# A change to a kernel

A Trainium2 kernel in raw Bass. Each change is traced through the code before it is run; then its result is given, and at the end why.

## The inputs

The reference program's inputs, by name, type and shape:

~~~text
x: float32 [4, 512, 512]
ctx_512: float32 [4, 512, 128]
L0_xattn_q_norm_w: float32 [512]
L0_xattn_k_norm_w: float32 [128]
L0_xattn_w_out: float32 [512, 512]
L0_ffn_W_router: float32 [512, 8]
L0_ffn_W_gate: float32 [512, 1376]
L0_ffn_W_up: float32 [512, 1376]
L0_ffn_W_down: float32 [1376, 512]
L0_ffn_sA_gate: float32 [512, 8]
L0_ffn_sB_gate: float32 [8, 1376]
L0_ffn_sA_up: float32 [512, 8]
L0_ffn_sB_up: float32 [8, 1376]
L0_ffn_sA_down: float32 [1376, 8]
L0_ffn_sB_down: float32 [8, 512]
L0_ffn_A_gate: float32 [8, 512, 8]
L0_ffn_B_gate: float32 [8, 8, 1376]
L0_ffn_A_up: float32 [8, 512, 8]
L0_ffn_B_up: float32 [8, 8, 1376]
L0_ffn_A_down: float32 [8, 1376, 8]
L0_ffn_B_down: float32 [8, 8, 512]
L0_ffn_expert_bias: float32 [8]
L1_xattn_W_k: float32 [128, 128]
L1_xattn_b_k: float32 [128]
L1_xattn_ln_gamma: float32 [512]
L1_xattn_ln_beta: float32 [512]
L1_ffn_router_w: float32 [64, 512]
L1_ffn_w_gate: float32 [64, 512, 192]
L1_ffn_w_up: float32 [64, 512, 192]
L1_ffn_w_down: float32 [64, 192, 512]
~~~

## The kernel

This version passes the check below. Parts that the changes do not touch are left out, as marked.

~~~python
import concourse.bass as bass
from concourse import mybir
F32 = mybir.dt.float32
F32R = mybir.dt.float32r
BF16 = mybir.dt.bfloat16
U32 = mybir.dt.uint32
ALU = mybir.AluOpType
ACT = mybir.ActivationFunctionType
AX = mybir.AxisListType.X
P = 128
B, T, C = 4, 512, 512
NT = T // P
KC = C // P
H, G = 16, 4
HPG = H // G
# ... lines 16 to 21 left out
NF = -(-DFF // P)
# ... lines 23 to 27 left out
E1, K1, F1, CAP = 64, 8, 192, 128
FH = F1 // 2
NTOK = B * T
ROWS = NTOK + P
HROW = C + E1
ABSENT = -3.0e38
EPS_LN, EPS_RMS, EPS_SIM = 1e-5, 1e-5, 1e-6
class Chain:
    def __init__(self, engine, sem, per, base=0):
        self.engine, self.sem, self.per, self.base, self.n = engine, sem, per, base, 0
# ... lines 38 to 47 left out
    def end(self):
        assert self.n == self.per, (self.sem, self.n, self.per)
def build(nc, x, ctx_in, w, out, hx):
# ... lines 51 to 56 left out
        t = nc.alloc_sbuf_tensor_at(name, shape, dt, offset=place["at"])
# ... lines 58 to 62 left out
    PS = nc.alloc_psum_tensor("PS", [P, 8 * 512], F32)
    def bank(i, a=0, b=512, parts=P):
        return PS[0:parts, i * 512 + a:i * 512 + b]
    projected = PS[:, 0:2 * 512].rearrange("p (t c) -> p t c", t=NT)[:, :, 0:PJ]
    ident = sb("ident", [P, P])
    identb = sb("identb", [P, P], BF16)
    mask_qk = sb("mask_qk", [P, P], BF16)
    mask_kq = sb("mask_kq", [P, P], BF16)
    zrow = sb("zrow", [1, 512], BF16)
    dummy = sb("dummy", [P, 1])
    revt = sb("revt", [E1, T])
    KEYS = [sb(f"KEYS{i}", [E1, CAP + T]) for i in range(2)]
# ... lines 75 to 96 left out
    rw = sb("rw", [P, KC, E1])
    X = sb("X", [P, NT, C])
    XIN = sb("XIN", [P, NT, C])
# ... lines 100 to 106 left out
    XN = sb("XN", [P, NT, C])
# ... lines 108 to 118 left out
    HN = sb("HN", [P, NT, HROW])
    KS = sb("KS", [P, NT, P])
    QS = [sb(f"QS{n}", [P, NT, P]) for n in range(HPG)]
    KST = sb("KST", [P, T], F32R)
    QST = [sb(f"QST{n}", [P, T], F32R) for n in range(HPG)]
# ... lines 124 to 157 left out
    XTF = sb("XTF", [P, KC, T])
# ... lines 159 to 161 left out
    MK = sb("MK", [P, NT, E1])
# ... lines 163 to 179 left out
    def cols(g, width, at=0, n=None):
# ... lines 181 to 201 left out
    S = {n: sem(n) for n in names}
# ... lines 203 to 214 left out
    def list_round(dve, n, c):
        step = Chain(dve, S["list_dve"], 6, n * 6)
        for h in range(2):
            src, dst = KEYS[h], KEYS[1 - h]
# ... lines 219 to 224 left out
    MAX_UNITS = [(3, 0, 2, 0, 512), (3, 2, 2, 1024, 512), (2, 0, 2, 0, 512), (2, 2, 2, 1024, 512),
                 (1, 0, 4, 0, 256), (0, 0, 4, 1024, 128)]
    PROB_UNITS = [(0, n, 1) for n in range(HPG)] + [(1, n, 1) for n in range(HPG)] + [(2, 0, 2), (2, 2, 2), (3, 0, 4)]
    FIRST_STACKS = ((0, 4), (1, 6), (2, 7), (3, 4), (4, 6))
    ACT_STACKS, DVE_STACKS = 5 + 3 * (G - 1), 2 * (G - 1)
    MU, PU = len(MAX_UNITS), len(PROB_UNITS)
    with nc.Block() as block:
        @block.sync
        def _(sp):
            def load_batch(b):
# ... lines 235 to 237 left out
                sp.dma_start(XIN[:, :, :], rows(x_rows, NT)).then_inc(S["x_loaded"], 16)
            load_batch(0)
            for dst, src in ((cq, w["cos_q"]), (sq, w["sin_q"]), (ck, w["cos_k"]), (sk, w["sin_k"])):
                sp.dma_start(dst[:, :, :], src).then_inc(tables_loaded, 16)
            for dst, src, n in ((wq_bc, w["wq"], C), (wkn_bc, w["wkn"], CKV)):
                sp.dma_start(dst[:, :], bcast(src, n)).then_inc(tables_loaded, 16)
            for dst, src in CONSTANTS:
                sp.dma_start(dst[(slice(None),) * len(src.shape)], src).then_inc(setup_loaded, 16)
            sp.dma_start(bk_col[:, :], w["bk"].rearrange("(p a) -> p a", a=1)).then_inc(setup_loaded, 16)
            for dst, src, n in ((gam, w["gamma"], T), (bet, w["beta"], T), (ebias, w["ebias"], E0)):
                sp.dma_start(dst[:, :], bcast(src, n)).then_inc(setup_loaded, 16)
            sp.wait_ge(setup_dve, 1)
            sp.dma_start(hx[NTOK:ROWS, :], ZR[:, :]).then_inc(S["hx_stored"], 16)
            sp.dma_start(out[NTOK:ROWS, :], ZR[:, 0:C]).then_inc(S["out_stored"], 16)
            with sp.Fori(0, B) as b:
                sp.wait_ge(S["v_ready"], 1 + G * (b + 1))
                alone(sp, "sp")
                sp.wait_ge(S["x1_ready"], 1 + NT * (b + 1))
# ... lines 256 to 259 left out
                sp.dma_start(revt[:, :], w["revt"][:, bass.ds(b * T, T)]).then_inc(S["rev_loaded"], 16)
                def load_w(f, slot):
# ... lines 262 to 266 left out
                    sp.dma_start(WRAW[slot][:, :], w["ffn"][bass.ds(f * P, P), :]).then_inc(w_loaded[slot], 16)
# ... lines 268 to 271 left out
                sp.wait_ge(S["key_ready"], 1 + b + 1)
                alone(sp, "sp")
                sp.dma_start(rows(hx[bass.ds(b * T, T), :], NT), HN[:, :, :]).then_inc(S["hx_stored"], 16)
                sp.dma_start(rows(out[bass.ds(b * T, T), :], NT), X[:, :, :]).then_inc(S["out_stored"], 16)
            sp.wait_ge(S["hx_stored"], 16 * (B + 1))
            sp.wait_ge(S["out_stored"], 16 * (B + 1))
        @block.gpsimd
        def _(pool):
# ... lines 280 to 284 left out
            def front_power(fb, n):
                pool.wait_ge(S["f_in"], 1 + 2 * fb + n)
# ... lines 287 to 291 left out
            def front_q(fb, t):
                pool.wait_ge(S["qab_ready"], 1 + NT * fb + t + 1)
                if not isinstance(t, int):
                    alone(pool, "pool")
                pool.tensor_tensor(QR[:, row(t), :], QA.unsqueeze(1), QB.unsqueeze(1), ALU.add).then_inc(S["q_ready"], 1)
            gstep = Chain(pool, S["g_pool"], POOL_G)
            def stacks(gi, g):
                gstep.base, gstep.n = gi * POOL_G, 0
                pool.wait_ge(S["stack_T"], 1 + 5 * gi)
                kin = KR[:, :, cols(g, HD)].unsqueeze(2).broadcast_to([P, NT, 2, HD])
# ... lines 302 to 306 left out
                for n in range(HPG):
                    qin = QR[:, :, cols(g, P, n * HD, HD)].unsqueeze(2).broadcast_to([P, NT, 2, HD])
# ... lines 309 to 313 left out
            def values(gi, g):
# ... lines 315 to 317 left out
                pool.tensor_copy(diagonal, CTX[:, :, cols(g, HD)].unsqueeze(2).broadcast_to(
                    [P, NT, HPG, HD])).then_inc(S["v_ready"], 1)
            def first_group(fb):
                pool.wait_ge(S["q_ready"], 1 + NT * (fb + 1))
                pool.wait_ge(S["k_ready"], 1 + fb + 1)
                stacks(fb * G, 0)
                values(fb * G, 0)
# ... lines 325 to 329 left out
            with pool.Fori(0, B) as b:
# ... lines 331 to 351 left out
                def hidden(f, slot):
                    pool.wait_ge(S["hid_ready"], 1 + b * NF + f + 1)
                    pool.wait_ge(S["dn_ps"], 1 + b * NF + f - 1)
                    hid_split(slot)
                def hid_split(slot):
                    alone(pool, "pool")
                    pool.tensor_copy(HH[slot][:, :], HID[:, :]).then_inc(S["hh_ready"], 1)
                def hidden_tail(f, slot):
                    pool.wait_ge(S["hh_ready"], 1 + b * NF + f + 1)
                    pool.tensor_tensor(HL[slot][:, :], HID[:, :], HH[slot][:, :], ALU.subtract).then_inc(S["hl_ready"], 1)
# ... lines 362 to 383 left out
        def _(act):
            act.wait_ge(setup_loaded, SETUP_LOADED)
            for dst, src in ((woH, wo_raw), (acH, ac_raw), (sel, sel_raw)):
                act.activation(dst[:, :, :], src[:, :, :], ACT.Copy).then_inc(setup_act, 1)
            act.activation(bdH[:, :], bd_raw[:, :], ACT.Copy).then_inc(setup_act, 1)
            def first_group(fb):
                act.wait_ge(S["ctxT_ps"], 1 + fb + 1)
                act.activation(XN[:, 3, :], bank(5), ACT.Copy).then_inc(S["ctxT_sb"], 1)
                for item, bk in FIRST_STACKS:
                    if item == 3:
                        act.wait_ge(S["kvT_ps"], 1 + fb + 1)
                        act.activation(KVT[:, :], bank(5), ACT.Identity, bias=bk_col[:, 0:1]).then_inc(S["kv_act"], 1)
                    act.wait_ge(S["stack_T"], 1 + 5 * G * fb + item + 1)
                    act.activation(([KST] + QST)[item][:, :], bank(bk), ACT.Copy).then_inc(S["stack_sb_a"], 1)
                act.wait_ge(S["kv_ps"], 1 + fb + 1)
                act.activation(KV[:, :, :], bank(7).rearrange("p (t d) -> p t d", t=NT),
                               ACT.Copy).then_inc(S["kv_row"], 1)
            first_group(0)
            with act.Fori(0, B) as b:
                def stacks(gi):
                    for item, dst in ((0, KST), (1, QST[0]), (3, QST[2])):
                        act.wait_ge(S["stack_T"], 1 + 5 * gi + item + 1)
                        act.activation(dst[:, :], bank(item), ACT.Copy).then_inc(S["stack_sb_a"], 1)
                def probabilities(gi):
                    for u, (j, n0, nh) in enumerate(PROB_UNITS):
                        act.wait_ge(S["st_ps"], 1 + PU * gi + u + 1)
                        act.activation(PTj(j)[:, n0:n0 + nh, :], bank(4 + u % 2, 0, nh * (NT - j) * P).rearrange(
                            "p (n q) -> p n q", n=nh), ACT.Exp).then_inc(S["pt_ready"], 1)
                def unload(gi):
# ... lines 413 to 415 left out
                    act.activation(SUMS[hi, :], PS[hi, 6 * 512:7 * 512], ACT.Copy).then_inc(S["sums_sb"], 1)
                    act.activation(SUMS[lo, :], PS[lo, 7 * 512:8 * 512], ACT.Copy).then_inc(S["sums_sb"], 1)
                    act.wait_ge(S["o_ready"], 1 + gi)
                    act.activation(UN[lo, :], PS[lo, 6 * 512:7 * 512], ACT.Copy).then_inc(S["out_sb"], 1)
                    act.activation(UN[hi, :], PS[hi, 7 * 512:8 * 512], ACT.Copy).then_inc(S["out_sb"], 1)
                with act.Fori(0, G - 1) as g:
                    probabilities(b * G + g)
                    stacks(b * G + g + 1)
                    unload(b * G + g)
                probabilities(b * G + G - 1)
# ... lines 426 to 432 stand in the diff
                                   ACT.Copy).then_inc(S["xT_hi"], 1)
                act.wait_ge(S["pj_ps"], 1 + 2 * (b + 1))
                act.activation(r8[0][:, :, :], projected[:, :, 0:E0], ACT.Exp, scale=-1.0).then_inc(S["sig_ready"], 1)
                N0, N1 = NF // 2 + 1, NF // 2
                def wg_hi(f, slot, loads):
                    act.wait_ge(w_loaded[slot], 16 * loads)
                    act.activation(WHI[slot][:, 0:WD], WRAW[slot][:, 0:WD], ACT.Copy).then_inc(S["wg_hi"], 1)
                def wd_hi(slot):
                    act.activation(WHI[slot][:, WD:WCOLS], WRAW[slot][:, WD:WCOLS], ACT.Copy).then_inc(S["wd_hi"], 1)
# ... lines 442 to 445 left out
                def chunk(f, slot, next_loads):
                    if next_loads is not None:
                        act.wait_ge(S["up_ps"], 1 + b * NF + f)
                        wg_hi(f + 1, 1 - slot, next_loads)
                    if not (isinstance(f, int) and f < 2):
                        act.wait_ge(S["dn_ps"], 1 + b * NF + f - 1)
                    wd_hi(slot)
                    silu(f)
                wg_hi(0, 0, b * N0 + 1)
                for h in range(2):
                    act.wait_ge(S["lx_ps"], 1 + 2 * b + h + 1)
                    act.activation(LXH[:, h, :], bank(6 + h, parts=LR), ACT.Copy).then_inc(S["lx_hi"], 1)
                act.wait_ge(S["wxT_ps"], 1 + b + 1)
                act.activation(WXT[:, :], bank(3, parts=LR), ACT.Copy).then_inc(S["wxT_sb"], 1)
                chunk(0, 0, b * N1 + 1)
                with act.Fori(0, NF // 2 - 1) as i:
                    for d in (1, 2):
                        chunk(2 * i + d, d % 2, (b * N0 + i + 2) if d == 1 else (b * N1 + i + 2))
                chunk(NF - 2, 1, (b + 1) * N0)
# ... lines 465 to 470 stand in the diff
                                   ACT.Copy).then_inc(S["xT3_sb"], 1)
                act.wait_ge(S["o1_ps"], 1 + b + 1)
                act.activation(OT1[:, :], bank(4), ACT.Copy, scale=float(C) ** -0.5).then_inc(S["o1_sb"], 1)
# ... lines 474 to 478 left out
                for t in range(NT):
                    act.wait_ge(S["xT4_ps"], 1 + NT * b + t + 1)
                    act.activation(XTF[:, :, t * P:(t + 1) * P], bank(4 + t).rearrange("p (k q) -> p k q", k=KC),
                                   ACT.Copy).then_inc(S["xT4_sb"], 1)
# ... lines 483 to 486 left out
        def _(dve):
# ... lines 488 to 490 left out
            def sig(instruction, name, value):
                instruction.then_inc(S[name], 1)
                dve.wait_ge(S[name], 1 + value)
            def front_norms(fb):
                fstep.base, fstep.n = fb * KSTEPS["f_dve"], 0
                dve.wait_ge(S["ctx_loaded"], 16 * (fb + 1))
                dve.wait_ge(S["x_loaded"], 16 * (fb + 1))
                alone(dve, "dve")
                for i in range(2 * NT):
                    ins = dve.bn_stats(FST6[:, i, :], CTX[:, i, :] if i < NT else XIN[:, i - NT, :])
                    if i < 2 * NT - 1:
                        ins.then_inc(S["f_dve"], 1)
                        fstep.n += 1
                    else:
                        fstep(ins)
                for i in range(2 * NT):
                    alone(dve, "dve")
                    ins = dve.bn_aggr(FMV[:, i, :], FST6[:, i, :])
                    if i < 2 * NT - 1:
                        ins.then_inc(S["f_dve"], 1)
                        fstep.n += 1
                    else:
                        fstep(ins)
                fstep(dve.tensor_tensor(fscale[:, :], FMV[:, 0:NT, 0], FMV[:, 0:NT, 0], ALU.mult))
                fstep(dve.tensor_tensor(fscale[:, :], fscale[:, :], FMV[:, 0:NT, 1], ALU.add))
# ... lines 516 to 521 stand in the diff
                sig(dve.tensor_scalar(fvar2[:, :], fscale[:, :], EPS_RMS, None, ALU.add), "f_in", 2 * fb + 2)
                dve.wait_ge(S["f_out"], 1 + 2 * fb + 2)
                fstep(dve.tensor_tensor(fscale[:, :], finv[:, NT:2 * NT], fms[:, :], ALU.mult))
            def rotary(xm, qa, qb, tab_c, tab_s, last):
# ... lines 526 to 528 left out
                last(dve.tensor_tensor(hv(qb, ROT, HD), hv(xm, 0, ROT), hv(tab_s, ROT, HD), ALU.mult))
            def front_q(fb, t):
                if isinstance(t, int):
                    xt, sc, mn, tc, ts = XIN[:, t, :], fscale[:, t:t + 1], FMV[:, NT + t, 0:1], cosw[:, t, :], sinw[:, t, :]
                else:
                    xt, sc, mn = (XIN[:, bass.ds(t, 1), :].rearrange("p t c -> p (t c)"), fscale[:, bass.ds(t, 1)],
                                  FMV[:, bass.ds(NT + t, 1), 0])
                    tc, ts = (tab[:, bass.ds(t, 1), :].rearrange("p t c -> p (t c)") for tab in (cosw, sinw))
                dve.wait_ge(S["q_ready"], 1 + NT * fb + t)
                fstep(dve.tensor_scalar(XW, xt, mn, sc, ALU.subtract, ALU.mult))
                rotary(XW, QA, QB, tc, ts, lambda ins: sig(ins, "qab_ready", NT * fb + t + 1))
            def front_k(fb):
                dve.wait_ge(S["q_ready"], 1 + NT * (fb + 1))
                flat = lambda ap: ap.rearrange("p t c -> p (t c)")
                fstep(dve.tensor_tensor(XW.rearrange("p (t c) -> p t c", t=NT), CTX[:, :, :],
                                        finv[:, 0:NT].unsqueeze(2).broadcast_to([P, NT, CKV]), ALU.mult))
                rotary(XW, QA, QB, flat(cosk[:, :, :]), flat(sink[:, :, :]), fstep)
                sig(dve.tensor_tensor(flat(KR[:, :, :]), QA, QB, ALU.add), "k_ready", fb + 1)
            setup = Chain(dve, setup_dve, None)
            setup(dve.memset(ZR[:, :], 0.0))
            setup(dve.memset(zrow[:, :], 0.0))
            setup(dve.memset(mhalf[:, :], -0.5))
            setup(dve.memset(V8[:, :, :], 0.0))
            for n in range(HPG):
                c0 = n * P + (n * HD + P // 2) % P
                setup(dve.memset(V8[:, :, c0:c0 + HD], 1.0))
# ... lines 555 to 560 stand in the diff
                                                     (cosk, sink, wkn_bc, ck, sk, G)):
                    def heads(ap, a, b):
                        return ap.rearrange("p (h d) -> p h d", h=nh)[:, :, a:b]
                    def table(ap, a, b):
                        return ap[:, t, a:b].unsqueeze(1).broadcast_to([P, nh, b - a])
# ... lines 566 to 580 left out
            with dve.Fori(0, B) as b:
# ... lines 582 to 585 left out
                def stats(tile, make, name):
                    for t in range(NT + 1):
                        if t < NT:
                            make(t)
                        if t > 0:
                            dve.wait_ge(S[name], 1 + NT * b + t)
                            n = step.post(dve.bn_stats(ST6[:, t - 1, :], tile(t - 1)))
                    step.need(n)
                    alone(dve, "dve")
                    for t in range(NT):
                        n = step.post(dve.bn_aggr(MV[:, t, :], ST6[:, t, :]))
                    step.need(n)
# ... lines 598 to 605 stand in the diff
                        dve.tensor_scalar(dst[:, t, 0:C], X[:, t, :], MV[:, t, 0:1], sm[1][:, t:t + 1],
                                          ALU.subtract, ALU.mult).then_inc(S[ready], 1)
                    dve.wait_ge(S[ready], 1 + NT * (b + 1))
                step(dve.memset(NM2[:, :], 0.0))
                alone(dve, "dve")
                def maxima(gi):
                    for i, (t, n0, nh, at, width) in enumerate(MAX_UNITS):
                        dve.wait_ge(S["s_ps"], 1 + MU * gi + i + 1)
                        src = PS[:, at:at + nh * width].rearrange("p (n k) -> p n k", n=nh)[:, :, 0:(t + 1) * P]
                        dve.tensor_reduce(NM[:, t * HPG + n0:t * HPG + n0 + nh], src, AX, ALU.max,
                                          negate=True).then_inc(S["s_max"], 1)
                    dve.wait_ge(S["s_max"], 1 + MU * (gi + 1))
                    dve.wait_ge(S["mt_ps"], 1 + gi)
                    gstep(dve.tensor_copy(NM2[:, 0:16].bitcast(F32R), NM[:, :]))
                    sig(dve.tensor_tensor(NM2[:, 32:48], NM[:, :], NM2[:, 0:16], ALU.subtract), "nm_ready", gi + 1)
                    dve.wait_ge(S["mt_ps"], 1 + gi + 1)
                    sig(dve.tensor_tensor(RM[:, :].rearrange("p (t q) -> p t q", t=NT),
                                          bank(3, 0, P).unsqueeze(1).broadcast_to([P, NT, P]), blockmask[:, :, :],
                                          ALU.mult), "rm_ready", gi + 1)
                def normalise(gi, g):
# ... lines 626 to 631 left out
                    sig(dve.tensor_copy(RDB[:, :, :], RD[:, :].unsqueeze(2).broadcast_to([P, NT * HPG, HD])),
# ... lines 633 to 637 left out
                    sig(dve.tensor_tensor(OT[:, row(g), :], bank(1).unsqueeze(1), UN[:, :].unsqueeze(1), ALU.mult),
# ... lines 639 to 642 left out
                with dve.Fori(0, G - 1) as g:
# ... lines 644 to 646 left out
                    for i, (item, bk, dst) in enumerate(((2, 2, QST[1]), (4, 5, QST[3]))):
                        dve.wait_ge(S["stack_T"], 1 + 5 * (gi + 1) + item + 1)
                        sig(dve.tensor_copy(dst[:, :], bank(bk)), "stack_sb_d", DVE_STACKS * b + 2 * g + i + 1)
                    maxima(gi + 1)
                    normalise(gi, g)
                gstep.end()
                gstep.base, gstep.n = (b * G + G - 1) * DVE_G + 1, 0
                normalise(b * G + G - 1, G - 1)
# ... lines 655 to 665 stand in the diff
                    sig(dve.tensor_tensor(XTL[:, :, sl], bank(4 + t).rearrange("p (k q) -> p k q", k=KC),
                                          XTH[:, :, sl], ALU.subtract), "xT_lo", NT * b + t + 1)
                n = step.post(dve.memset(WX[:, :, 0:R0], 1.0 / R0))
                dve.wait_ge(S["sig_ready"], 1 + b + 1)
                step(dve.tensor_scalar(r8[1][:, :, :], r8[0][:, :, :], 1.0, None, ALU.add))
                step(dve.reciprocal(r8[0][:, :, :], r8[1][:, :, :]))
                step(dve.tensor_tensor(r8[1][:, :, :], r8[0][:, :, :],
                                       ebias[:, :].unsqueeze(1).broadcast_to([P, NT, E0]), ALU.add))
# ... lines 674 to 684 left out
                step(dve.tensor_reduce(sm[2][:, :], r8[2][:, :, :], AX, ALU.add))
                step(dve.tensor_scalar(sm[3][:, :], sm[2][:, :], 1e-8, float(R0), ALU.add, ALU.mult))
                step(dve.reciprocal(sm[2][:, :], sm[3][:, :]))
                step(dve.tensor_tensor(r8[3][:, :, :], r8[2][:, :, :],
                                       sm[2][:, :].unsqueeze(2).broadcast_to([P, NT, E0]), ALU.mult))
                step(dve.tensor_copy(WX[:, :, R0:LR].rearrange("p t (e r) -> p t e r", e=E0),
                                     r8[3][:, :, :].unsqueeze(3).broadcast_to([P, NT, E0, R0])))
                sig(dve.tensor_tensor(LG[:, :, :, :], projected[:, :, E0:PJ].rearrange("p t (h r) -> p t h r", h=2),
                                      WX[:, :, :].unsqueeze(2).broadcast_to([P, NT, 2, LR]), ALU.mult),
                    "lg_ready", b + 1)
                def w_rest(n, slot, a, z, hi, lo):
# ... lines 696 to 705 stand in the diff
                    sig(dve.tensor_tensor(HID[:, :], SIL[:, :], bank(1), ALU.mult), "hid_ready", b * NF + f + 1)
                w_rest(0, 0, 0, WD, "wg_hi", "wg_lo")
                for h in range(2):
                    dve.wait_ge(S["lx_hi"], 1 + 2 * b + h + 1)
# ... lines 710 to 717 stand in the diff
                    for d in (1, 2):
                        chunk(2 * i + d, d % 2)
                        list_round(dve, (NF // 2 - 1) * 2 * b + 2 * i + d - 1, 2 * i + d - 1)
# ... lines 721 to 723 left out
                chunk(NF - 2, 1)
# ... lines 725 to 727 left out
                chunk(NF - 1, 0, last=True)
                dve.wait_ge(S["ha_ps"], 1 + b + 1)
                dve.wait_ge(S["wxT_sb"], 1 + b + 1)
# ... lines 731 to 740 stand in the diff
                for t in range(NT):
                    scaled[t] = step.post(dve.scalar_tensor_tensor(
                        out=Y[:, t, :], in0=bank(t), scalar=MV[:, t, 0:1], in1=gam[:, :],
                        op0=ALU.subtract, op1=ALU.mult))
                inverse_root()
                for t in range(NT + 1):
                    if t < NT:
                        step.need(scaled[t])
                        shifted[t] = step.post(dve.scalar_tensor_tensor(
                            out=Y[:, t, :], in0=Y[:, t, :], scalar=sm[1][:, t:t + 1], in1=bet[:, :],
                            op0=ALU.mult, op1=ALU.add))
# ... lines 752 to 755 left out
                dve.wait_ge(S["e_ready"], 1 + NT * (b + 1))
                step(dve.reciprocal(sm[2][:, :], ssum[:, :]))
                def x3(t):
                    dve.scalar_tensor_tensor(out=X[:, t, :], in0=Y[:, t, :], scalar=sm[2][:, t:t + 1],
                                             in1=X[:, t, :], op0=ALU.mult, op1=ALU.add).then_inc(S["x3_ready"], 1)
# ... lines 761 to 767 stand in the diff
                dve.wait_ge(S["lgt_exp"], 1 + b + 1)
                step(dve.tensor_reduce(sm[2][:, :], SC[:, :, :], AX, ALU.add))
                step(dve.reciprocal(sm[3][:, :], sm[2][:, :]))
                step(dve.tensor_tensor(SC[:, :, :], SC[:, :, :], sm[3][:, :].unsqueeze(2).broadcast_to([P, NT, E1]),
# ... lines 772 to 780 left out
                sig(dve.tensor_scalar(MK[:, :, :], SR[:, :, :], 0.0, None, ALU.is_lt), "mk_ready", b + 1)
                step(dve.tensor_tensor(SR[:, :, :], MK[:, :, :], SC[:, :, :], ALU.mult))
                step(dve.tensor_reduce(sm[2][:, :], SR[:, :, :], AX, ALU.add))
                step(dve.tensor_scalar(sm[3][:, :], sm[2][:, :], 1e-20, None, ALU.add))
                step(dve.reciprocal(sm[2][:, :], sm[3][:, :]))
                step(dve.tensor_tensor(HN[:, :, C:HROW], SR[:, :, :],
# ... lines 787 to 793 stand in the diff
        def _(pe):
            def three(dst, a, b_, first, last, **kw):
                pe.matmul(dst, a[0], b_[0], start=first, stop=False, **kw)
                pe.matmul(dst, a[0], b_[1], start=False, stop=False, **kw)
                return pe.matmul(dst, a[1], b_[0], start=False, stop=last, **kw)
            def stack_T(gi, items):
                for item, bk in items:
                    pe.wait_ge(S["stack_ready"], 1 + 5 * gi + item + 1)
# ... lines 802 to 807 stand in the diff
                    mm = pe.transpose(bank(5, t * P, (t + 1) * P), CTX[:, t, :], ident[:, :])
                mm.then_inc(S["ctxT_ps"], 1)
                if o1_read is not None:
                    pe.wait_ge(S["o1_sb"], o1_read)
                stack_T(fb * G, FIRST_STACKS[0:3])
                pe.wait_ge(S["ctxT_sb"], 1 + fb + 1)
                ctxT = XN[:, 3, :]
                pe.matmul(bank(5), wk[:, :], ctxT, start=True, stop=True).then_inc(S["kvT_ps"], 1)
                for i in (3, 4):
                    pe.wait_ge(S["stack_sb_a"], 1 + ACT_STACKS * fb + i - 2)
                    stack_T(fb * G, FIRST_STACKS[i:i + 1])
                pe.wait_ge(S["stack_sb_a"], 1 + ACT_STACKS * fb + 3)
                pe.wait_ge(S["kv_act"], 1 + fb + 1)
                for t in range(NT):
                    mm = pe.transpose(bank(7, t * P, (t + 1) * P), KVT[:, t * P:(t + 1) * P], ident[:, :])
# ... lines 823 to 846 stand in the diff
                    if "scores" in parts:
                        pe.wait_ge(S["pt_ready"], 1 + PU * gi + max(u - 1, 0))
                        masks((4 + u % 2) * 512, nh, n_q, 0, mask_kq)
                    for n in range(nh):
                        at = (4 + u % 2) * 512 + n * n_q
                        if "scores" in parts:
                            pe.matmul(PS[:, at:at + n_q], KST[:, j * P:(j + 1) * P], QST[n0 + n][:, j * P:T],
                                      start=False, stop=False, skip_group_check=True)
                        if "maxima" in parts:
                            mm = pe.matmul(PS[:, at:at + n_q], sel[:, n0 + n, :], RM[:, j * P:T], start=False,
                                           stop=True, skip_group_check=True)
                    if "maxima" in parts:
                        mm.then_inc(S["st_ps"], 1)
                def times_v(gi, *units):
                    for u in units:
                        j, n0, nh = PROB_UNITS[u]
# ... lines 863 to 868 left out
                        for n in range(n0, n0 + nh):
                            mm = pe.matmul(bank(6 + n // 2, j * P, T), V8[:, j, n * P:(n + 1) * P], PTj(j)[:, n, :],
                                           start=(j == 0 and n % 2 == 0), stop=(j == NT - 1), skip_group_check=True)
                        if u == PU - 1:
                            mm.then_inc(S["pv_ps"], 1)
                def divisors(gi, part):
                    if part == "sums":
                        pe.wait_ge(S["sums_sb"], 1 + 2 * (gi + 1))
                        for t in range(NT):
                            mm = pe.transpose(bank(0, t * P, (t + 1) * P), SUMS[:, t * P:(t + 1) * P], ident[:, :])
                        mm.then_inc(S["sums_T"], 1)
                    else:
                        pe.wait_ge(S["sums_inv"], 1 + gi + 1)
                        for t in range(NT):
                            mm = pe.matmul(bank(1, t * P, (t + 1) * P), RDB[:, t * HPG:(t + 1) * HPG, :].rearrange(
                                "p n d -> p (n d)"), ident[:, :], start=True, stop=True)
# ... lines 885 to 893 left out
                def group(gi, g, following):
# ... lines 895 to 915 left out
                    if following:
                        pe.wait_ge(S["stack_sb_a"], 1 + ACT_STACKS * b + 5 + 3 * (g + 1))
                        pe.wait_ge(S["stack_sb_d"], 1 + DVE_STACKS * b + 2 * (g + 1))
                        max_unit(gi + 1, 0)
                        max_unit(gi + 1, 1)
                        times_v(gi, 5)
                        max_unit(gi + 1, 2)
                        times_v(gi, 6)
                        max_unit(gi + 1, 3)
                        times_v(gi, 7)
                        max_unit(gi + 1, 4)
                        times_v(gi, 8)
                        max_unit(gi + 1, 5)
# ... lines 929 to 932 left out
                    else:
                        times_v(gi, 5, 6, 7, 8, 9, 10)
                        divisors(gi, "sums")
# ... lines 936 to 945 stand in the diff
                alone(pe, "pe")
                with pe.Fori(0, G - 1) as g:
                    group(b * G + g, g, True)
                group(b * G + G - 1, G - 1, False)
                for k0, k1 in ((0, KC - 1), (KC - 1, KC)):
# ... lines 951 to 954 left out
                    else:
                        pe.wait_ge(S["oT_last_lo"], 1 + b + 1)
# ... lines 957 to 964 stand in the diff
                    pe.wait_ge(S["xn_ready"], 1 + NT * b + t + 1)
                    for k in range(KC):
                        mm = pe.transpose(bank(4 + t, k * P, (k + 1) * P), XN[:, t, k * P:(k + 1) * P], ident[:, :])
# ... lines 968 to 976 left out
                def gate_up(f, slot):
                    hi, lo = WHI[slot], WLO[slot]
                    pe.wait_ge(S["wg_lo"], 1 + b * NF + f + 1)
                    for h, (bk, free, done) in enumerate(((0, "sil_ready", "gate_ps"), (1, "hid_ready", "up_ps"))):
                        pe.wait_ge(S[free], 1 + b * NF + f)
                        for k in range(KC):
                            c0 = k * 2 * P + h * P
                            three(bank(bk), (hi[:, c0:c0 + P], lo[:, c0:c0 + P]), (XTH[:, k, :], XTL[:, k, :]),
                                  k == 0, False)
                        c0 = WBG + h * P
                        three(bank(bk), (hi[0:LR, c0:c0 + P], lo[0:LR, c0:c0 + P]), (LXH[:, h, :], LXL[:, h, :]),
                              False, True).then_inc(S[done], 1)
                def down(f, slot):
                    hi, lo = WHI[slot], WLO[slot]
                    pe.wait_ge(S["wd_lo"], 1 + b * NF + f + 1)
                    pe.wait_ge(S["hl_ready"], 1 + b * NF + f + 1)
                    three(bank(2, parts=LR), (hi[:, WAD:WAD + LR], lo[:, WAD:WAD + LR]),
                          (HH[slot][:, :], HL[slot][:, :]), False, False, skip_group_check=True)
                    for t in range(NT):
                        sl = slice(t * P, (t + 1) * P)
                        mm = three(bank(4 + t), (HH[slot][:, sl], HL[slot][:, sl]),
                                   (hi[:, WD:WD + C], lo[:, WD:WD + C]), False, False, skip_group_check=True)
                    mm.then_inc(S["dn_ps"], 1)
                pe.wait_ge(S["lg_ready"], 1 + b + 1)
                for h in range(2):
                    for t in range(NT):
                        mm = pe.transpose(bank(6 + h, t * P, (t + 1) * P, parts=LR), LG[:, t, h, :], ident[:, :])
                    mm.then_inc(S["lx_ps"], 1)
                for t in range(NT):
                    mm = pe.transpose(bank(3, t * P, (t + 1) * P, parts=LR), WX[:, t, :], ident[:, :])
# ... lines 1007 to 1014 stand in the diff
                        gate_up(2 * i + d, d % 2)
                        down(2 * i + d - 1, (d + 1) % 2)
                slot = (NF - 1) % 2
                hi, lo = WHI[slot], WLO[slot]
                pe.wait_ge(S["wd_lo"], 1 + b * NF + NF)
                pe.wait_ge(S["hl_ready"], 1 + b * NF + NF)
                three(bank(2, parts=LR), (hi[:, WAD:WAD + LR], lo[:, WAD:WAD + LR]), (HH[slot][:, :], HL[slot][:, :]),
                      False, True, skip_group_check=True).then_inc(S["ha_ps"], 1)
                for t in range(NT):
                    sl = slice(t * P, (t + 1) * P)
                    mm = three(bank(4 + t), (HH[slot][:, sl], HL[slot][:, sl]),
                               (hi[:, WD:WD + C], lo[:, WD:WD + C]), False, False, skip_group_check=True)
                mm.then_inc(S["dn_ps"], 1)
                pe.wait_ge(S["ld_lo"], 1 + b + 1)
                for t in range(NT):
                    sl = slice(t * P, (t + 1) * P)
                    three(bank(4 + t), (LDH[:, sl], LDL[:, sl]), (bdH[:, :], bdL[:, :]), False, True,
                          skip_group_check=True).then_inc(S["ffn_ps"], 1)
                for t in range(NT):
                    pe.wait_ge(S["xn3_ready"], 1 + NT * b + t + 1)
                    for k in range(KC):
                        mm = pe.transpose(bank(t, k * P, (k + 1) * P), XN[:, t, k * P:(k + 1) * P], ident[:, :])
                    mm.then_inc(S["xT3_ps"], 1)
                pe.wait_ge(S["xT3_sb"], 1 + NT * (b + 1))
                for k in range(KC):
                    mm = pe.matmul(bank(4), KV[:, k, :], XTF[:, k, :], start=(k == 0), stop=(k == KC - 1))
# ... lines 1041 to 1046 left out
                pe.wait_ge(S["stack_sb_a"], 1 + ACT_STACKS * (b + 1) + 5)
                pe.wait_ge(S["kv_act"], 1 + b + 2)
                pe.wait_ge(S["kv_row"], 1 + b + 2)
                for t in range(NT):
                    pe.wait_ge(S["xn4_ready"], 1 + NT * b + t + 1)
                    for k in range(KC):
                        mm = pe.transpose(bank(4 + t, k * P, (k + 1) * P), HN[:, t, k * P:(k + 1) * P], ident[:, :])
                    mm.then_inc(S["xT4_ps"], 1)
# ... lines 1055 to 1069 stand in the diff
    NW = NX = 12
    W1 = [sb(f"W1_{s}", [P, KC, 2 * F1]) for s in range(NW)]
    W2 = [sb(f"W2_{s}", [FH, 2, C]) for s in range(NW)]
# ... lines 1073 to 1093 left out
    with nc.Block() as block:
        @block.sync
        def _(sp):
# ... lines 1097 to 1109 left out
            experts(sp, reload, NW, E1)
        @block.gpsimd
        def _(pool):
# ... lines 1113 to 1120 left out
            def scatter(e, s, first=False):
# ... lines 1122 to 1127 left out
                pool.indirect_dma_start(out=out, out_offset=bass.IndirectOffsetOnAxis(ap=IDX1[s][:, 0:1], axis=0),
                                        in_=YE[s % 4][:, :], in_offset=None, compute_op=ALU.add,
# ... lines 1130 to 1141 left out
            experts(pool, expert, NX - AHEAD, E1 - AHEAD)
            for e in range(E1 - AHEAD, E1):
                scatter(e, e % NX)
            pool.wait_ge(scattered, 16 * E1)
        @block.tensor
        def _(pe):
            def rows_T(e, s, r):
                pe.wait_ge(gathered[s], 16 * (r + 1))
                pe.wait_ge(M["xgt_sb"], 1 + e - 1 if not isinstance(e, int) or e > 1 else 1)
                for k in range(KC):
                    mm = pe.transpose(bank(s % 2, k * P, (k + 1) * P), XG[s][:, k * P:(k + 1) * P], ident[:, :])
# ... lines 1153 to 1163 left out
            def hidden_T(e, s):
                pe.wait_ge(M["hm"], 1 + e + 1)
                pe.wait_ge(M["hmt_sb"], 1 + e)
                for h in range(2):
                    mm = pe.transpose(bank(4 + s % 2, h * P, (h + 1) * P, parts=FH), HM[s % 2][:, h * FH:(h + 1) * FH],
                                      ident[:, :])
# ... lines 1170 to 1177 left out
            pe.transpose(bank(0, 0, E1), LST[:, :], ident[0:E1, 0:E1]).then_inc(lst_ps, 1)
# ... lines 1179 to 1182 left out
            def expert(e, s, r):
                last = isinstance(e, int) and e == E1 - 1
                gate_up(e, s, r, lambda: hidden_T(e - 1, (s - 1) % NW))
                if not last:
                    rows_T(e + 1, (s + 1) % NW, r + (s + 1) // NW)
                down(e - 1, (s - 1) % NW, r if s else r - 1)
            experts(pe, expert, 1, E1)
            hidden_T(E1 - 1, (E1 - 1) % NW)
            down(E1 - 1, (E1 - 1) % NW, (E1 - 1) // NW)
        @block.scalar
        def _(act):
            def rows_T(e, u):
                act.wait_ge(M["xgt_ps"], 1 + e + 1)
                act.wait_ge(M["gu_ps"], 1 + e - 1 if not isinstance(e, int) or e > 1 else 1)
                act.activation(XGT[u][:, :, :], bank(u).rearrange("p (k q) -> p k q", k=KC),
                               ACT.Copy).then_inc(M["xgt_sb"], 1)
# ... lines 1199 to 1202 left out
            def down(e, s):
# ... lines 1204 to 1206 left out
                act.activation(YE[s % 4][:, :], bank(6 + s % 2), ACT.Copy).then_inc(M["y_sb"], 1)
# ... lines 1208 to 1210 left out
            def expert(e, s, r):
                silu(e, s % 2)
                if not (isinstance(e, int) and e == E1 - 1):
# ... lines 1214 to 1217 left out
            experts(act, expert, 5, E1)
            down(E1 - 1, (E1 - 1) % NW)
        @block.vector
        def _(dve):
            dve.tensor_copy(KEYS[0][:, 0:CAP], LST[:, :]).then_inc(lst_ready, 1)
# ... lines 1223 to 1225 left out
            with dve.Fori(0, CAP // 16) as i:
                list_round(dve, done + i, i)
            dve.wait_ge(S["list_dve"], 6 * (done + CAP // 16))
# ... lines 1229 to 1231 left out
            step = Chain(dve, S["list_dve"], 4, 6 * (done + CAP // 16))
            lt = bank(0, 0, E1)
            step(dve.tensor_scalar(lv[:, :], lt, 0.0, None, ALU.is_gt))
            step(dve.tensor_scalar(LT[:, :], lt, -1.0, float(2 * NTOK), ALU.mult, ALU.add))
            step(dve.tensor_scalar(LT[:, :], LT[:, :], dummy[:, 0:1], None, ALU.subtract))
            step(dve.tensor_tensor(LT[:, :], LT[:, :], lv[:, :], ALU.mult))
            dve.tensor_scalar(IDX[:, :], LT[:, :], dummy[:, 0:1], None, ALU.add).then_inc(idx_ready, 1)
# ... lines 1239 to 1247 left out
            def hidden_T(e, u):
                dve.wait_ge(M["hmt_ps"], 1 + e + 1)
                dve.wait_ge(M["y_ps"], 1 + e - 1 if not isinstance(e, int) or e > 1 else 1)
                dve.tensor_copy(HMT[u][:, :, :], bank(4 + u, 0, 2 * P, parts=FH).rearrange(
# ... lines 1252 to 1262 left out
def shape_constants():
# ... lines 1264 to 1273 left out
    c["revt"] = np.tile(2 * NTOK - np.arange(NTOK, dtype=np.float32), (E1, 1))
# ... lines 1275 to 1338 left out
~~~

## The check

Each version is built for the chip and then run in the instruction-level simulator with its race detector on. The run must end, and the outputs must be finite and agree with the reference within bounds. A version can fail by a data race, a semaphore race, a deadlock, NaN or inf, wrong values, a read of memory that it has not written, or a refusal by the build. The simulator fills memory that was never written with NaN and refuses most reads of bytes that still belong to an earlier tile.

## Change 1, to the kernel above

~~~diff
--- before.py
+++ after.py
@@ -426,7 +426,10 @@
                 unload(b * G + G - 1)
                 act.wait_ge(S["o_ready"], 1 + G * (b + 1))
                 act.activation(OTH[:, G - 1, :], OT[:, G - 1, :], ACT.Copy).then_inc(S["oT_last_hi"], 1)
-                act.wait_ge(S["op_ps"], 1 + NT * (b + 1))
+                act.wait_ge(S["out_stored"], 16 * (b + 1))
+                for t in range(NT):
+                    act.wait_ge(S["op_ps"], 1 + NT * b + t + 1)
+                    act.activation(X[:, t, :], bank(2 + t), ACT.Copy).then_inc(S["x1_ready"], 1)
                 for t in range(NT):
                     act.wait_ge(S["xT_ps"], 1 + NT * b + t + 1)
                     act.activation(XTH[:, :, t * P:(t + 1) * P], bank(4 + t).rearrange("p (k q) -> p k q", k=KC),
@@ -465,6 +468,9 @@
                 chunk(NF - 1, 0, None)
                 act.wait_ge(S["ld_ready"], 1 + b + 1)
                 act.activation(LDH[:, :], LD[:, :], ACT.Copy).then_inc(S["ld_hi"], 1)
+                for t in range(NT):
+                    act.wait_ge(S["ffn_ps"], 1 + NT * b + t + 1)
+                    act.activation(X[:, t, :], bank(4 + t), ACT.Copy).then_inc(S["x2_ready"], 1)
                 for t in range(NT):
                     act.wait_ge(S["xT3_ps"], 1 + NT * b + t + 1)
                     act.activation(XTF[:, :, t * P:(t + 1) * P], bank(t).rearrange("p (k q) -> p k q", k=KC),
@@ -516,6 +522,7 @@
                 fstep(dve.tensor_scalar(fvar[:, 0:NT], fscale[:, :], EPS_RMS, None, ALU.add))
                 sig(dve.tensor_scalar(fvar[:, NT:2 * NT], FMV[:, NT:2 * NT, 1], EPS_LN, None, ALU.add),
                     "f_in", 2 * fb + 1)
+            def front_scales(fb):
                 dve.wait_ge(S["f_out"], 1 + 2 * fb + 1)
                 fstep(dve.tensor_tensor(fscale[:, :], finv[:, NT:2 * NT], finv[:, NT:2 * NT], ALU.mult))
                 fstep(dve.tensor_tensor(fscale[:, :], fscale[:, :], FMV[:, NT:2 * NT, 1], ALU.mult))
@@ -555,6 +562,7 @@
             setup(dve.memset(LST[:, :], 0.0))
             setup(dve.memset(KEYS[0][:, CAP:CAP + T], 0.0))
             front_norms(0)
+            front_scales(0)
             dve.wait_ge(tables_loaded, 16 * 6)
             for t in range(NT):
                 for tab_c, tab_s, wt, c_, s_, nh in ((cosw, sinw, wq_bc, cq, sq, H),
@@ -598,8 +606,8 @@
                 def variances(eps):
                     norms[0] += 1
                     sig(dve.tensor_scalar(sm[0][:, :], MV[:, :, 1], eps, None, ALU.add), "norm_in", 4 * b + norms[0])
-                def layer_norm(make, name, dst, ready):
-                    stats(lambda t: X[:, t, :], make, name)
+                def layer_norm(make, made, dst, ready):
+                    stats(lambda t: X[:, t, :], make, made)
                     variances(EPS_LN)
                     inverse_root()
                     for t in range(NT):
@@ -655,11 +663,7 @@
                 dve.wait_ge(S["oT_last_hi"], 1 + b + 1)
                 sig(dve.tensor_tensor(OTL[:, G - 1, :], OT[:, G - 1, :], OTH[:, G - 1, :], ALU.subtract),
                     "oT_last_lo", b + 1)
-                dve.wait_ge(S["out_stored"], 16 * (b + 1))
-                def x1(t):
-                    dve.wait_ge(S["op_ps"], 1 + NT * b + t + 1)
-                    dve.tensor_tensor(X[:, t, :], bank(2 + t), XIN[:, t, :], ALU.add).then_inc(S["x1_ready"], 1)
-                layer_norm(x1, "x1_ready", XN, "xn_ready")
+                layer_norm(lambda t: None, "x1_ready", XN, "xn_ready")
                 for t in range(NT):
                     dve.wait_ge(S["xT_hi"], 1 + NT * b + t + 1)
                     sl = slice(t * P, (t + 1) * P)
@@ -696,10 +700,11 @@
                     dve.wait_ge(S[hi], 1 + b * NF + n + 1)
                     sig(dve.tensor_tensor(WLO[slot][:, a:z], WRAW[slot][:, a:z], WHI[slot][:, a:z], ALU.subtract),
                         lo, b * NF + n + 1)
-                def chunk(f, slot, last=False):
+                def chunk(f, slot, last=False, meanwhile=lambda: None):
                     if not last:
                         w_rest(f + 1, 1 - slot, 0, WD, "wg_hi", "wg_lo")
                     w_rest(f, slot, WD, WCOLS, "wd_hi", "wd_lo")
+                    meanwhile()
                     dve.wait_ge(S["sil_ready"], 1 + b * NF + f + 1)
                     dve.wait_ge(S["up_ps"], 1 + b * NF + f + 1)
                     dve.wait_ge(S["hl_ready"], 1 + b * NF + f)
@@ -710,8 +715,8 @@
                     sig(dve.tensor_tensor(LXL[:, h, :], bank(6 + h, parts=LR), LXH[:, h, :], ALU.subtract),
                         "lx_lo", 2 * b + h + 1)
                 step(dve.tensor_copy(KEYS[0][:, 0:CAP], LST[:, :]))
-                chunk(0, 0)
-                front_norms(b + 1)
+                chunk(0, 0, meanwhile=lambda: front_norms(b + 1))
+                front_scales(b + 1)
                 fdone = fstep.n
                 alone(dve, "dve")
                 with dve.Fori(0, NF // 2 - 1) as i:
@@ -731,10 +736,7 @@
                 sig(dve.tensor_tensor(LD[:, :], bank(2, parts=LR), WXT[:, :], ALU.mult), "ld_ready", b + 1)
                 dve.wait_ge(S["ld_hi"], 1 + b + 1)
                 sig(dve.tensor_tensor(LDL[:, :], LD[:, :], LDH[:, :], ALU.subtract), "ld_lo", b + 1)
-                def x2(t):
-                    dve.wait_ge(S["ffn_ps"], 1 + NT * b + t + 1)
-                    dve.tensor_tensor(X[:, t, :], bank(4 + t), X[:, t, :], ALU.add).then_inc(S["x2_ready"], 1)
-                layer_norm(x2, "x2_ready", XN, "xn3_ready")
+                layer_norm(lambda t: None, "x2_ready", XN, "xn3_ready")
                 stats(bank, lambda t: None, "sim_ps")
                 variances(EPS_SIM)
                 scaled, shifted, peaks = [0] * NT, [0] * NT, 0
@@ -761,7 +763,7 @@
                 dve.wait_ge(S["hx_stored"], 16 * (b + 1))
                 layer_norm(x3, "x3_ready", HN, "xn4_ready")
                 dve.wait_ge(S["lgt_ps"], 1 + b + 1)
-                lg = bank(0, 0, NT * E1).rearrange("p (t e) -> p t e", t=NT)
+                lg = bank(4, 0, NT * E1).rearrange("p (t e) -> p t e", t=NT)
                 step(dve.tensor_reduce(sm[2][:, :], lg, AX, ALU.max))
                 sig(dve.tensor_tensor(SC[:, :, :], lg, sm[2][:, :].unsqueeze(2).broadcast_to([P, NT, E1]),
                                       ALU.subtract), "lgt_max", b + 1)
@@ -787,7 +789,7 @@
                                        sm[2][:, :].unsqueeze(2).broadcast_to([P, NT, E1]), ALU.mult))
                 dve.wait_ge(S["rev_loaded"], 16 * (b + 1))
                 dve.wait_ge(S["mk_ps"], 1 + b + 1)
-                sig(dve.tensor_tensor(KEYS[0][:, CAP:CAP + T], bank(1, parts=E1), revt[:, :],
+                sig(dve.tensor_tensor(KEYS[0][:, CAP:CAP + T], bank(5, parts=E1), revt[:, :],
                                       ALU.mult), "key_ready", b + 1)
             step.end()
         @block.tensor
@@ -802,6 +804,23 @@
                     for t in range(NT):
                         mm = pe.transpose(bank(bk, t * P, (t + 1) * P), ([KS] + QS)[item][:, t, :], ident[:, :])
                     mm.then_inc(S["stack_T"], 1)
+            def masks(at, nh, width, c, mask):
+                per = min(nh, 512 // width)
+                for n in range(0, nh, per):
+                    blocks = PS[:, at + n * width:at + (n + per) * width].rearrange("p (n k) -> p n k", n=per)
+                    pe.matmul(blocks[:, :, c:c + P], identb[:, :], mask[:, :].unsqueeze(1).broadcast_to(
+                        [P, per, P]), start=True, stop=False, skip_group_check=True)
+            def max_unit(gi, i):
+                t, n0, nh, at, width = MAX_UNITS[i]
+                n_keys = (t + 1) * P
+                if i >= 2:
+                    pe.wait_ge(S["s_max"], 1 + MU * gi + i - 1)
+                masks(at, nh, width, t * P, mask_qk)
+                for n in range(nh):
+                    a = at + n * width
+                    mm = pe.matmul(PS[:, a:a + n_keys], QST[n0 + n][:, t * P:(t + 1) * P], KST[:, 0:n_keys],
+                                   start=False, stop=True, skip_group_check=True)
+                mm.then_inc(S["s_ps"], 1)
             def first_group(fb, o1_read):
                 pe.wait_ge(S["ctx_loaded"], 16 * (fb + 1))
                 for t in range(NT):
@@ -823,24 +842,12 @@
                 mm.then_inc(S["kv_ps"], 1)
             pe.wait_ge(setup_loaded, SETUP_LOADED)
             first_group(0, None)
+            pe.wait_ge(S["stack_sb_a"], 1 + 5)
+            pe.wait_ge(S["kv_act"], 1 + 1)
+            pe.wait_ge(S["kv_row"], 1 + 1)
+            max_unit(0, 0)
+            max_unit(0, 1)
             with pe.Fori(0, B) as b:
-                def masks(at, nh, width, c, mask):
-                    per = min(nh, 512 // width)
-                    for n in range(0, nh, per):
-                        blocks = PS[:, at + n * width:at + (n + per) * width].rearrange("p (n k) -> p n k", n=per)
-                        pe.matmul(blocks[:, :, c:c + P], identb[:, :], mask[:, :].unsqueeze(1).broadcast_to(
-                            [P, per, P]), start=True, stop=False, skip_group_check=True)
-                def max_unit(gi, i):
-                    t, n0, nh, at, width = MAX_UNITS[i]
-                    n_keys = (t + 1) * P
-                    if i >= 2:
-                        pe.wait_ge(S["s_max"], 1 + MU * gi + i - 1)
-                    masks(at, nh, width, t * P, mask_qk)
-                    for n in range(nh):
-                        a = at + n * width
-                        mm = pe.matmul(PS[:, a:a + n_keys], QST[n0 + n][:, t * P:(t + 1) * P], KST[:, 0:n_keys],
-                                       start=False, stop=True, skip_group_check=True)
-                    mm.then_inc(S["s_ps"], 1)
                 def prob_unit(gi, u, parts="scores maxima"):
                     j, n0, nh = PROB_UNITS[u]
                     n_q = (NT - j) * P
@@ -936,10 +943,7 @@
                 def rows_of_maxima(gi):
                     pe.wait_ge(S["nm_ready"], 1 + gi + 1)
                     pe.transpose(bank(3, 0, P), NM2[:, :], ident[:, :]).then_inc(S["mt_ps"], 1)
-                pe.wait_ge(S["stack_sb_a"], 1 + ACT_STACKS * b + 5)
-                pe.wait_ge(S["kv_act"], 1 + b + 1)
-                pe.wait_ge(S["kv_row"], 1 + b + 1)
-                for i in range(MU):
+                for i in range(2, MU):
                     max_unit(b * G, i)
                 rows_of_maxima(b * G)
                 open_group(b * G)
@@ -957,8 +961,10 @@
                     for t in range(NT):
                         sl = slice(t * P, (t + 1) * P)
                         for k in range(k0, k1):
+                            if k == 0:
+                                pe.matmul(bank(2 + t), ident[:, :], XIN[:, t, :], start=True, stop=False)
                             mm = three(bank(2 + t), (OTH[:, k, sl], OTL[:, k, sl]), (woH[:, k, :], woL[:, k, :]),
-                                       k == 0, k == KC - 1)
+                                       False, k == KC - 1)
                         if k1 == KC:
                             mm.then_inc(S["op_ps"], 1)
                 for t in range(NT):
@@ -1007,8 +1013,10 @@
                 mm.then_inc(S["wxT_ps"], 1)
                 pe.wait_ge(S["lx_lo"], 1 + 2 * (b + 1))
                 gate_up(0, 0)
-                for bk in (2, 4, 5, 6, 7):
-                    pe.matmul(bank(bk), zrow[:, 0:P], zrow[:, :], start=True, stop=False, skip_group_check=True)
+                pe.matmul(bank(2), zrow[:, 0:P], zrow[:, :], start=True, stop=False, skip_group_check=True)
+                pe.wait_ge(S["x1_ready"], 1 + NT * (b + 1))
+                for t in range(NT):
+                    pe.matmul(bank(4 + t), ident[:, :], X[:, t, :], start=True, stop=False, skip_group_check=True)
                 alone(pe, "pe")
                 with pe.Fori(0, NF // 2) as i:
                     for d in (1, 2):
@@ -1055,15 +1063,16 @@
                 for t in range(NT):
                     pe.wait_ge(S["xT4_sb"], 1 + NT * b + t + 1)
                     for k in range(KC):
-                        mm = pe.matmul(bank(0, t * E1, (t + 1) * E1), XTF[:, k, t * P:(t + 1) * P], rw[:, k, :],
+                        mm = pe.matmul(bank(4, t * E1, (t + 1) * E1), XTF[:, k, t * P:(t + 1) * P], rw[:, k, :],
                                        start=(k == 0), stop=(k == KC - 1))
                 mm.then_inc(S["lgt_ps"], 1)
+                max_unit((b + 1) * G, 0)
+                max_unit((b + 1) * G, 1)
                 pe.wait_ge(S["mk_ready"], 1 + b + 1)
                 alone(pe, "pe")
                 for t in range(NT):
-                    mm = pe.transpose(bank(1, t * P, (t + 1) * P, parts=E1), MK[:, t, :], ident[:, :])
+                    mm = pe.transpose(bank(5, t * P, (t + 1) * P, parts=E1), MK[:, t, :], ident[:, :])
                 mm.then_inc(S["mk_ps"], 1)
-                pe.wait_ge(S["key_ready"], 1 + b + 1)
     place["at"] = part3_base
     LT = sb("LT", [P, E1])
     lv = sb("lv", [P, E1])
~~~

### Trace

1. The diff, hunk by hunk:
 - ACT, after `oT_last_hi`: waits `out_stored`, then per t waits `op_ps` and copies bank 2+t to `X`, incrementing `x1_ready`.
 - ACT, after `ld_hi`: copies bank 4+t to `X`, incrementing `x2_ready`.
 - DVE: `front_norms` is split and `front_scales` is its second half, also called in setup.
 - DVE: `layer_norm` renames a parameter. `x1` and `x2` go, with their waits on `out_stored`, `op_ps` and `ffn_ps`.
 - DVE: `chunk` gets `meanwhile`, which runs `front_norms(b + 1)` before the `sil_ready` wait of chunk 0.
 - DVE and PE: logits move from bank 0 to 4, the mask transpose from bank 1 to 5.
 - PE: `masks` and `max_unit` move out of the loop. Units 0 and 1 run before the loop and at each batch's end; the loop top starts at i=2 and loses three waits.
 - PE: `ident` times `XIN` opens banks 2..5, and `ident` times `X` opens banks 4..7 in place of `zrow`.
 - PE: the tail wait on `key_ready` goes.

2. x1 arithmetic. `pe.matmul(bank(2 + t), ident, XIN[:, t, :], start=True, stop=False)` gives ident.T @ XIN = XIN, 512 fp32 columns, exactly one bank. `three` now gets first=False, so all its parts add onto bits that the seed set. The seed is at k==0, inside pass (0, 3); pass (3, 4) does not seed again. The sum is XIN plus the projection. The operands are SBUF fp32 and the output PSUM fp32, which is legal.

3. Is XIN in place when PE reads it, and kept until then? DVE waited `x_loaded` before `front_norms(b)`. PE's reads follow DVE results of that batch through the stacks and `nm_ready`. SP reloads XIN after `x1_ready` reaches 1+4(b+1). That now comes from ACT after `op_ps`, which PE increments only after the seed reads. DVE's own XIN reads in `front_q` precede `oT_last_lo`, which PE waits for before the last pass. The chain DVE, PE, ACT, SP covers both readers.

4. Who else holds `X` when ACT writes it? The earlier DMA `out[...] <- X` is covered by `out_stored` 16(b+1): b=0 needs 16, the ZR store; b=1 needs 32; b=3 needs 64. Each value is met by full counts only, because batch b's store is issued after `key_ready` of b, later than this wait. DVE's reads of X in the preceding batch come before `key_ready`, which SP awaited. Closed.

5. `x1_ready` at DVE: `stats` waits 1+4b+t for t=1..4 before `bn_stats` of tile t-1; ACT increments once per tile. At b=0 the values are 2..5, at b=3 14..17. The no-op `make` adds no step. The removed operations were not `step` calls, so `step.end()` sees the same count. PE reuses banks 4 and 5 for transposes only after `xn_ready`, which follows all four `x1_ready`, hence ACT's reads. No bank is shared at that moment.

6. The x2 seed. PE waits `x1_ready` 1+4(b+1), then opens banks 4..7 with X. Banks 6 and 7 held the lx transposes; `lx_lo` 1+2(b+1) is awaited before `gate_up(0, 0)`, and `lx_lo` needs `lx_hi`. Banks 4 and 5 were read for XTH and XTL. DVE forms `lg_ready` and `lx_lo` after all `xT_lo`, so those reads too are done. Later `three` calls into banks 2 and 4..7 all use start=False; bank 2 keeps its `zrow` opening. The result is x1 plus FFN.

7. Can x2 overwrite X too early or deadlock? ACT writes `X[:, t]` after `ffn_ps` t, which follows PE's seed in program order; the Trainium skill's TensorE page says matmuls start and complete in program order. DVE's read of X for XN precedes `xn_ready`. For progress: ACT gives `ld_hi` first, DVE gives `ld_lo`, PE gives `ffn_ps`, ACT gives `x2_ready`, DVE gives `xn3_ready`, PE gives `xT3_ps`, ACT next waits for that. No cycle. PE's bank 4 matmul of KV waits `xT3_sb`, after ACT's bank reads.

8. The front split. `front_norms` ends in `sig(..., "f_in", 2fb+1)`, which waits on DVE's own increment. `front_scales` then starts with the `f_out` wait and keeps the same fstep calls in order; `fstep.n` persists. In setup both are called back to back, as earlier. For b=0, `front_norms(1)` waits for `x_loaded` 32, which needs SP past `v_ready` and `x1_ready`; both precede chunk 0. SP lines 256 to 259 are left out. Does Pool block? If Pool takes `hidden(0)` first, DVE reaches `hid_ready` without needing `f_out`; if it takes `front_power` first, `f_in` now comes sooner. Either order progresses. PE meanwhile has `wg_lo` for chunk 1 and `wd_lo` for chunk 0, because `meanwhile` stands after both `w_rest` calls. FMV and fscale of batch b were last read in the earlier fronts on DVE.

9. Hoisted units. Unit 0 writes banks 0 and 1, unit 1 banks 2 and 3. Before the loop the three waits for batch 0 (`stack_sb_a` 6, `kv_act` 2, `kv_row` 2) stand. In the loop, `stack_sb_a` 1+ACT_STACKS*(b+1)+5 is awaited before the xn4 transposes, so KST and QST of batch b+1 are complete. Count of `s_ps`: 2 before the loop, 4 at the top gives 7 for b=0, as `maxima(0)` wants 2..7; `following` groups add 6 each; the tail adds 2 for the next batch. Unit 2 still waits `s_max` 1+MU*gi+1 and unit 3 the next one. The last batch leaves two unread increments; no printed line waits for them, and the next block's bank 0 transpose is on PE too.

10. Are banks 0..3 free at the tail? DVE read the sim banks in the first `scalar_tensor_tensor` pass, before `e_ready`, x3 and `xn4_ready`. PE has waited all four `xn4_ready`. Logits and the mask used to be there, and both have moved. Free.

11. Banks 4 and 5. Logits for t=0 start in bank 4 after `xT4_sb` 1+4b+1, so ACT's read of bank 4 is finished; later ACT reads are banks 5..7. Mask transposes into bank 5 come after all four `xT4_sb`. DVE reads bank 4 for `lg` and then bank 5 for KEYS, matching the writers' offsets (4*64=256 columns, and 512 columns on 64 partitions).

12. Does losing `key_ready` expose bank 5? The next PE work is `max_unit(b * G, i)` for units 2 to 5 in banks 0 to 3, then `rows_of_maxima`, which waits `nm_ready`. DVE posts that after `maxima`, after `sig(... "key_ready")` in its program, itself waited. Only then does `open_group` (body left out) follow, with probabilities in banks 4 and 5. The same path covers MK and the bank 4 reads.

13. Weighing: every removed wait has a replacement path, counts agree, and the fp32 identity seeds alter only summation order. The riskiest access is the early `max_unit((b + 1) * G, 0/1)` over banks 0..3. The four `xn4_ready` waits close it for the sim reads, and `nm_ready` closes the dropped `key_ready`. Left-out SP and Pool lines keep some residual risk. The forecast is that the version passes.

Verdict before the run: it passes the check (chance of passing: 85 in 100).

### Result

The version passed the check.

## Why change 1 passed

A near version failed with a data race:

~~~text
PsumBankConflict: PSUM bank conflict (core 0): Activation READ(PS) and the earlier DVE READ(PS) both use PSUM bank 2, partitions 0-31, and nothing orders them: the earlier instruction is DVE instruction #143 and engine Activation is only synchronized with DVE instructions through #142.
Prior Instruction I-1589 : DVE BNStats wait:S[op_ps]>=R[DVE_tmp_1421] out=[dt.float32@ST6_86_set:[[24, 128], [1, 6]]] in=[dt.float32@PS_set+1024:[[4096, 128], [1, 512]]]  update:S[dve_step]++1
[cut]
~~~

From that version to this one:

~~~diff
--- before.py
+++ after.py
@@ -607,9 +607,8 @@
                     norms[0] += 1
                     sig(dve.tensor_scalar(sm[0][:, :], MV[:, :, 1], eps, None, ALU.add), "norm_in", 4 * b + norms[0])
-                def layer_norm(tile, make, made, in_x, dst, ready):
-                    stats(tile, make, made)
+                def layer_norm(make, made, dst, ready):
+                    stats(lambda t: X[:, t, :], make, made)
                     variances(EPS_LN)
                     inverse_root()
-                    dve.wait_ge(S[in_x], 1 + NT * (b + 1))
                     for t in range(NT):
                         dve.tensor_scalar(dst[:, t, 0:C], X[:, t, :], MV[:, t, 0:1], sm[1][:, t:t + 1],
@@ -665,5 +664,5 @@
                 sig(dve.tensor_tensor(OTL[:, G - 1, :], OT[:, G - 1, :], OTH[:, G - 1, :], ALU.subtract),
                     "oT_last_lo", b + 1)
-                layer_norm(lambda t: bank(2 + t), lambda t: None, "op_ps", "x1_ready", XN, "xn_ready")
+                layer_norm(lambda t: None, "x1_ready", XN, "xn_ready")
                 for t in range(NT):
                     dve.wait_ge(S["xT_hi"], 1 + NT * b + t + 1)
@@ -738,5 +737,5 @@
                 dve.wait_ge(S["ld_hi"], 1 + b + 1)
                 sig(dve.tensor_tensor(LDL[:, :], LD[:, :], LDH[:, :], ALU.subtract), "ld_lo", b + 1)
-                layer_norm(lambda t: bank(4 + t), lambda t: None, "ffn_ps", "x2_ready", XN, "xn3_ready")
+                layer_norm(lambda t: None, "x2_ready", XN, "xn3_ready")
                 stats(bank, lambda t: None, "sim_ps")
                 variances(EPS_SIM)
@@ -763,5 +762,5 @@
                                              in1=X[:, t, :], op0=ALU.mult, op1=ALU.add).then_inc(S["x3_ready"], 1)
                 dve.wait_ge(S["hx_stored"], 16 * (b + 1))
-                layer_norm(lambda t: X[:, t, :], x3, "x3_ready", "x3_ready", HN, "xn4_ready")
+                layer_norm(x3, "x3_ready", HN, "xn4_ready")
                 dve.wait_ge(S["lgt_ps"], 1 + b + 1)
                 lg = bank(4, 0, NT * E1).rearrange("p (t e) -> p t e", t=NT)
~~~

The place most easily broken is the new split of work on banks 2 to 5 and 4 to 7. ACT now empties them with `act.activation(X[:, t, :], bank(2 + t), ACT.Copy)` after `op_ps` and `bank(4 + t)` after `ffn_ps`, so DVE must not read the same bank unordered. In this version it does not touch them there: `stats(lambda t: X[:, t, :], make, made)` reads SBUF, and `made` is `x1_ready` or `x2_ready`, which ACT increments after its copy.

The near version passed `bank(2 + t)` with `"op_ps"` to `layer_norm`. DVE's BNStats and ACT's copy then waited on the same PE increment, and nothing ordered one against the other. The message names that DVE read: `wait:S[op_ps]`, `PS_set+1024`, which is bank 2 at 512 fp32 per bank. The ACT read is likely the copy into `X`. The `ffn_ps` call had the same form; the message does not reach it.

The deciding rule is in the message and in the Trainium skill's PSUM page: two engines on one bank and quadrant need an order, reads against reads included. The near version's later wait on `x1_ready` stood after the statistics, too late for them.

On a chip. No chip run of this version is shown, and a pass in the simulator leaves that open.

The trace in hindsight. The forecast was right. Step 5 decided it: DVE waits `x1_ready` 2..5 at b=0 and 14..17 at b=3, one ACT increment per tile, before `bn_stats` of X. Step 7 gives the order of the second residual, though it does not spell out that DVE's statistics also read X after `x2_ready`. Step 3 rested partly on the left-out reload lines of SP, and step 8 on the left-out Pool order, for which it tried both cases. The pass settles both doubts for the simulator.

To carry over. When evacuation of a PSUM bank moves to another engine, check that the former reader takes the SBUF copy, or reads the bank, behind that engine's semaphore; two engines' reads of one bank and quadrant released by the same matmul semaphore, with nothing else to order them, are unordered and conflict on the bank.
